# A change to a kernel

A Trainium2 kernel in raw Bass. Each change is traced through the code before it is run; then its result is given, and at the end why.

## The inputs

From the reference program:

~~~python
kernel_name = 'mk_macaron_d1_jaxref_r4_b288b8'
_drawn_inputs = setup_inputs
def setup_inputs(seed: int=0):
    np.random.seed(seed)
    _w = jnp.asarray
    def _L0_attn_setup():
        import jax, jax.numpy as jnp
        import numpy as np
        HIDDEN = 256
        HEADS = 16
        HEAD_DIM = HIDDEN // HEADS
        ROPE_BASE = 10000.0
        def _rope_cos_sin(seq_len, dim):
            inv_freq = 1.0 / ROPE_BASE ** (jnp.arange(0, dim, 2, dtype=jnp.float32) / dim)
            t = jnp.arange(seq_len, dtype=jnp.float32)
            freqs = jnp.einsum('i,j->ij', t, inv_freq)
            emb = jnp.concatenate([freqs, freqs], axis=-1)
            return (jnp.cos(emb), jnp.sin(emb))
        def _apply_rope(x, cos, sin):
            x1, x2 = (x[..., 0::2], x[..., 1::2])
            c = cos[..., :x1.shape[-1]]
            s = sin[..., :x1.shape[-1]]
            return jnp.concatenate([x1 * c - x2 * s, x1 * s + x2 * c], axis=-1)
        key = jax.random.key(seed)
        ks = jax.random.split(key, 9)
        B, S = (4, 512)
        lim = 1.0 / np.sqrt(HIDDEN)
        def lin(kw, kb):
            W = jax.random.uniform(kw, (HIDDEN, HIDDEN), jnp.float32, -lim, lim)
            b = jax.random.uniform(kb, (HIDDEN,), jnp.float32, -lim, lim)
            return (W, b)
        Wq, bq = lin(ks[0], ks[1])
        Wk, bk = lin(ks[2], ks[3])
        Wv, bv = lin(ks[4], ks[5])
        Wo, bo = lin(ks[6], ks[7])
        x = jax.random.normal(ks[8], (B, S, HIDDEN), jnp.float32)
        return {'x': x, 'Wq': Wq, 'bq': bq, 'Wk': Wk, 'bk': bk, 'Wv': Wv, 'bv': bv, 'Wo': Wo, 'bo': bo}
    _L0_attn_in = _L0_attn_setup()
    def _L0_ffn_setup():
        import jax, jax.numpy as jnp
        import numpy as np
        B, T, D, E, TOP_K = (4, 1024, 256, 8, 2)
        CAPACITY_FACTOR = 1.5
        key = jax.random.key(seed)
        k1, k2, k3 = jax.random.split(key, 3)
        x = jax.random.normal(k1, (B, T, D), dtype=jnp.float32)
        Wr = jax.random.normal(k2, (E, D), dtype=jnp.float32) * 0.02
        We = jax.random.normal(k3, (E, D, D), dtype=jnp.float32) * 0.02
        return {'x': x, 'Wr': Wr, 'We': We}
    _L0_ffn_in = _L0_ffn_setup()
    _d = {'L0_attn_x': _L0_attn_in['x'], 'L0_attn_Wq': _L0_attn_in['Wq'], 'L0_attn_bq': _L0_attn_in['bq'], 'L0_attn_Wk': _L0_attn_in['Wk'], 'L0_attn_bk': _L0_attn_in['bk'], 'L0_attn_Wv': _L0_attn_in['Wv'], 'L0_attn_bv': _L0_attn_in['bv'], 'L0_attn_Wo': _L0_attn_in['Wo'], 'L0_attn_bo': _L0_attn_in['bo'], 'L0_ffn_Wr': _L0_ffn_in['Wr'], 'L0_ffn_We': _L0_ffn_in['We']}
    _x0 = _d['L0_attn_x']
    _d['L0_attn_x'] = jax.random.normal(jax.random.fold_in(jax.random.key(seed), 1), (2, 4096, 256), dtype=_x0.dtype)
    del _x0
    return _d
def setup_inputs(seed=0):
    import zlib
    import numpy as np
    out = dict(_drawn_inputs(seed))
    spreads = {}
    factors = {'L0_attn_Wq': 8.0,
     'L0_attn_bq': 8.0,
     'L0_attn_Wk': 8.0,
     'L0_attn_bk': 8.0,
     'L0_attn_Wv': 6.153,
     'L0_attn_bv': 4.923,
     'L0_attn_bo': 3.107}
    for name, (base, spread) in spreads.items():
        noise = np.random.default_rng([zlib.crc32(name.encode()), seed]).standard_normal(out[name].shape)
        drawn = base * np.exp(spread * noise) if base else spread * noise
        out[name] = jnp.asarray(drawn.astype(out[name].dtype))
    for name, factor in factors.items():
        out[name] = (out[name] * factor).astype(out[name].dtype)
    return out
~~~

## The kernel

This version passes the check below. Parts that the changes do not touch are left out, as marked.

~~~python
import concourse.bass as bass
import numpy as np
from concourse import mybir
from collections import namedtuple
from contextlib import ExitStack
F32 = mybir.dt.float32
BF16 = mybir.dt.bfloat16
F32R = mybir.dt.float32r
ALU = mybir.AluOpType
ACT = mybir.ActivationFunctionType
AX = mybir.AxisListType
P = 128
B, S, D = 2, 4096, 256
H, HD = 16, 16
E, TOPK = 8, 2
CAP = int(S * TOPK / E * 1.5) + 1
EPS = 1e-5
NC = D // P
NT = B * S // P
TG = 4
GT = TG * P
NG = NT // TG
GB = NG // B
SCALE = HD ** -0.5
DMA = 16
def hold(eng, sem, value, tick):
    eng.wait_ge(sem, value)
    eng.sem_inc(tick, 1)
def loop(nc, eng, first, end):
    return nc.Fori(first, end, engines=bass.OrderedEngineSet([eng.engine]), hint_back_edge=True)
class Chain:
    def __init__(self, eng, sem, per_round, rounds_done):
        self.eng, self.sem, self.per_round, self.n = eng, sem, per_round, 0
        self.base = rounds_done * per_round if rounds_done is not None else 0
    def add(self, ins):
# ... lines 36 to 44 left out
def need(eng, sem, value):
    if not (isinstance(value, int) and value <= 0):
        eng.wait_ge(sem, value)
# ... lines 48 to 51 left out
def shared_tiles(nc, ctx):
    def sb(n, shape, dt=F32):
        return ctx.enter_context(nc.sbuf_tensor(f"sh_{n}", shape, dt))
# ... lines 55 to 57 left out
HALF = P // 2
BL = 32
PB = H // 2
ROWS = HD * len(TERMS)
QU = 512
TI = QU // P
CW = 1024
CQ = S // CW
RED = 2 * TI * CQ
def opening_tiles(nc, ctx):
    def sb(n, shape, dt=F32):
        return ctx.enter_context(nc.sbuf_tensor(f"at_{n}", shape, dt))
# ... lines 70 to 77 left out
        last = pe.matmul(bank[:, h * GT:(h + 1) * GT], q[rows, base + i * P:base + (i + 1) * P],
                         k[rows, c * CW + h * GT:c * CW + (h + 1) * GT], start=True, stop=True)
# ... lines 80 to 91 left out
def ahead_tiles(nc, ctx):
    def sb(n, shape, dt=F32):
        return ctx.enter_context(nc.sbuf_tensor(f"bk_{n}", shape, dt))
    def sem(n):
        return nc.alloc_semaphore(f"bk_{n}")
    return Ahead([sb(f"at{u}", [P, NC, GT]) for u in range(2)], [sb(f"rec{u}", [2 * H, GT], F32R) for u in range(2)],
                 [sb(f"x{u}", [P, TG, D]) for u in range(2)], sb("wo", [P, NC, D]), sb("bo", [P, D]), sb("bv", [P, NC, P]), sb("spread32", [2 * H, P]),
# ... lines 99 to 103 left out
def front_phase(nc, name, shared, opening, by_head, x, x1, weights, biases, consts, tables, parts, v_out):
# ... lines 105 to 116 left out
    NEWTON = 6
    with ExitStack() as ctx:
        def sb(n, shape, dt=F32):
            return ctx.enter_context(nc.sbuf_tensor(f"{name}_{n}", shape, dt))
        def ps(n, banks):
            return ctx.enter_context(nc.psum_tensor(f"{name}_{n}", [P, banks * GT], F32))
        def sem(n):
            return nc.alloc_semaphore(f"{name}_{n}")
        ident, wr, before, ones, order, weh, wel = shared
        before32, keep = sb("before32", [P, P]), sb("keep", [P, NG])
        wr8, lts = sb("wr8", [P, NC, E]), sb("lts", [P, P])
# ... lines 128 to 131 left out
        xn = [sb(f"xn{k}", [P, TG, D]) for k in range(2)]
        pq_in = xn[1][:, :, :].rearrange("p i d -> p (i d)").rearrange("p (c w f) -> p c w f", c=NC, w=4)
        xt = [sb(f"xt{k}", [P, NC, GT]) for k in range(2)]
        xh = [[sb(f"xh{k}{u}", [P, NC, GT], F32R) for u in range(2 - k)] for k in range(2)]
# ... lines 136 to 138 left out
        var, root, r0, r1, rs, nb = ([sb(f"{n}{k}", [P, TG]) for k in range(2)]
# ... lines 140 to 145 left out
        chosen, pre, run = sb("chosen", [P, TG, E], BF16), sb("pre", [P, TG, E], BF16), sb("run", [P, E])
        weight = [sb(f"weight{u}", [P, TG, E]) for u in range(2)]
# ... lines 148 to 151 left out
        rot = sb("rot", [P, 2, GT])
        pt = sb("parts", [P, 2, 2, 2, GT], F32R)
        vt = sb("v", [P, H, TG, HD])
        first = [ps("ps01", 2), ps("ps2z", 2), ps("pT", 2)]
        pe_s = [first[0][:, 0:GT], first[0][:, GT:2 * GT], first[1][:, 0:GT]]
# ... lines 157 to 166 stand in the diff
        s_a, s_var, s_root, s_nw = ([sem(f"{n}{k}") for k in range(2)] for n in ("stats", "var", "root", "newton"))
        s_xn, s_tr, s_ev, s_xl = ([sem(f"{n}{k}") for k in range(2)] for n in ("xn", "tr", "turned", "xlow"))
        s_lg, s_pk, s_sel, s_ro, s_gap, s_ex, s_w0 = (sem(n) for n in ("lg", "pick", "sel", "route", "gap", "exp", "w0"))
        s_ch, s_pp, s_rm, s_wt = (sem(n) for n in ("chosen", "pos", "room", "weight"))
        s_mm, s_ac = sem("mm"), sem("acc")
        s_qk, s_v, s_qe, s_vc = (sem(n) for n in ("qk", "v", "evac", "vadd"))
        s_mu, s_po, s_r, s_hi, s_lo = (sem(n) for n in ("mult", "pool", "rot", "hi", "lo"))
        s_pt, s_sv = [sem(f"ptout{w}") for w in range(2)], sem("vout")
        s_kp, s_ra = sem("keep"), sem("odds")
        s_tick = sem("tick")
        SPLIT = [(1, 0), (0, 1), (0, 0)]
        def iterations(eng, body, end=NG + 2):
# ... lines 179 to 187 left out
        with nc.Block() as block:
# ... lines 189 to 243 left out
            def _(pe):
                def turn(k, n):
# ... lines 246 to 251 left out
                    else:
                        pe.wait_ge(s_ev[0], n + 2)
                    for c in range(NC):
                        for i in range(TG):
                            last = pe.transpose(pT[c][:, i * P:(i + 1) * P],
# ... lines 257 to 263 stand in the diff
                                             start=(c == 0), stop=(c == NC - 1))
                    last.then_inc(s_lt, 1)
                def logits_turn(n):
                    need(pe, s_le, n + 1)
                    need(pe, s_sel, n)
                    pe.transpose(pl, lts[:, :], ident[:, :]).then_inc(s_lg, 1)
                def positions(n):
# ... lines 271 to 273 left out
                    pe.matmul(pp, ones[:, :], pre[:, :, :].rearrange("p i e -> p (i e)"), start=False, stop=True)\
                      .then_inc(s_pp, 1)
                def experts(g, u, start, end):
                    if start == 0:
                        need(pe, s_xl[0], g + 1)
                    for n in range(start, end):
# ... lines 280 to 285 left out
                        for t, (a, b) in enumerate(SPLIT):
                            for c in range(NC):
                                last = pe.matmul(pe_s[BANK[n]][:, :], (xh, xl)[a][0][u][:, c, i * P:(i + 1) * P],
# ... lines 289 to 315 stand in the diff
                router(0)
                logits_turn(0)
                pe.wait_ge(s_wl, 2)
                positions(0)
                def opening_products(start, end):
                    for n in range(start, end):
                        if n == 0:
                            pe.wait_ge(opening.s_ld, 4 * len(TERMS) * DMA)
                            pe.wait_ge(s_ac, NG * STEPS)
                            pe.wait_ge(s_rm, NG)
                        if n == LATE:
                            pe.wait_ge(s_ev[1], NG)
                        used = [m for m in range(n) if FIRST[m] == FIRST[n]]
                        if used:
                            pe.wait_ge(opening.s_max, used[-1] + 1)
                        max_products(pe, first[FIRST[n]], opening.q, opening.k, 0, n).then_inc(opening.s_first, 1)
# ... lines 332 to 346 stand in the diff
                        experts(g, u, 0, NP + 1)
                    if older:
                        values(g - 2)
# ... lines 350 to 376 left out
            def _(ac):
                def take_root(k, n):
                    need(ac, s_var[k], n + 1)
                    ac.activation(root[k][:, :], var[k][:, :], ACT.Sqrt).then_inc(s_root[k], 1)
                def normalise(k, n, src):
                    need(ac, s_nw[k], (n + 1) * NEWTON)
                    need(ac, s_tr[k], n)
                    for i in range(TG):
                        last = ac.activation(xn[k][:, i, :], src[:, i, :], ACT.Identity, bias=nb[k][:, i:i + 1],
                                             scale=rs[k][:, i:i + 1])
                    last.then_inc(s_xn[k], 1)
                def take_values(n):
                    need(ac, s_v, n + 1)
                    need(ac, s_sv, n * DMA)
                    for i in range(TG):
                        last = ac.activation(vt[:, :, i, :], pq[i // 2][:, (i % 2) * D:(i % 2 + 1) * D]
                                             .rearrange("p (h d) -> p h d", d=HD), ACT.Copy)
                    last.then_inc(s_vc, 1)
                def turned(k, n, u):
# ... lines 396 to 402 stand in the diff
                def evacuate(n, w):
                    need(ac, s_qk, n * 2 + (w + 1))
                    need(ac, s_r, n * 2 + (w - 1))
                    for h, dst in enumerate((ev, od)):
                        last = ac.activation(dst[w][:, :], pq[h][:, :], ACT.Identity, bias=bs[:, 2 * w + h:2 * w + h + 1],
                                             scale=SCALE if w == 0 else 1.0)
                    last.then_inc(s_qe, 1)
                def high(n, w):
                    need(ac, s_r, n * 2 + (w + 1))
                    need(ac, s_pt[w], n * (4 * DMA))
                    ac.activation(pt[:, 0, w, :, :], rot[:, :, :], ACT.Copy).then_inc(s_hi, 1)
                def exponential(n):
                    need(ac, s_gap, n + 1)
                    need(ac, s_wt, n)
                    ac.activation(ex[:, :], gap[:, :], ACT.Exp).then_inc(s_ex, 1)
# ... lines 418 to 420 left out
                ac.activation(weh[:, :, :, :].rearrange("p c e f -> p (c e f)"),
                              pt[:, :, :, :, :].bitcast(F32).rearrange("p n w h t -> p (n w h t)"), ACT.Copy).then_inc(s_wh, 1)
# ... lines 423 to 425 left out
                ac.activation(wvh[:, :, :], pv_in[:, :, :], ACT.Copy).then_inc(s_wh, 1)
                exponential(0)
                ac.activation(bs[:, 0:2], bqk[:, 0:2], ACT.Copy, scale=SCALE)
                ac.activation(bs[:, 2:4], bqk[:, 2:4], ACT.Copy).then_inc(s_wh, 1)
# ... lines 430 to 459 left out
            def _(ve):
# ... lines 461 to 470 left out
                def newton(k, n):
                    ve.wait_ge(s_root[k], n + 1)
                    need(ve, s_xn[k], n)
                    ch = Chain(ve, s_nw[k], NEWTON, n)
                    ch.step(ve.reciprocal(r0[k][:, :], root[k][:, :]))
                    ch.step(ve.tensor_tensor(r1[k][:, :], r0[k][:, :], r0[k][:, :], ALU.mult))
                    ch.step(ve.tensor_tensor(rs[k][:, :], r1[k][:, :], var[k][:, :], ALU.mult))
                    ch.step(ve.tensor_scalar(r1[k][:, :], rs[k][:, :], -0.5, 1.5, ALU.mult, ALU.add))
                    ch.step(ve.tensor_tensor(rs[k][:, :], r0[k][:, :], r1[k][:, :], ALU.mult))
                    ch.add(ve.scalar_tensor_tensor(out=nb[k][:, :], in0=mv[k][:, :, 0], scalar=-1.0, in1=rs[k][:, :],
                                                   op0=ALU.mult, op1=ALU.mult))
                    ch.close()
# ... lines 483 to 523 left out
                def room(n):
# ... lines 525 to 527 left out
                def odds(n):
# ... lines 529 to 633 left out
            def _(gp):
# ... lines 635 to 697 left out
                def products(n, u, w):
                    gp.tensor_tensor(ec[:, :], ev[w][:, :], cs[u][:, 0, :], ALU.mult)
                    gp.tensor_tensor(os_[:, :], od[w][:, :], cs[u][:, 1, :], ALU.mult).then_inc(s_mu, 1)
                def rotate(n, w):
# ... lines 702 to 705 left out
                    gp.tensor_tensor(rot[:, 1, :], es[:, :], oc[:, :], ALU.add).then_inc(s_r, 1)
                def low(n, w):
                    hold(gp, s_hi, n * 2 + (w + 1), s_tick)
                    gp.tensor_tensor(pt[:, 1, w, :, :], rot[:, :, :], pt[:, 0, w, :, :].bitcast(F32),
                                     ALU.subtract).then_inc(s_lo, 1)
                def turned(n, u, it, w):
                    turns(n, u, it, w)
                    products(n, u, w)
# ... lines 714 to 728 left out
    score, sums, before = [], [], []
# ... lines 730 to 741 left out
def attend_phase(nc, name, shared, opening, parts, v_in, out, rows_dram, ahead, late, sources, constants):
    NPAIR = B * H // 2
    SB = S // QU
    KT = S // P
# ... lines 746 to 749 left out
    LAG = 4
    TILES = 2 * KT
    COPY_AT = 2 * LAG
# ... lines 753 to 758 stand in the diff
    PIECES = 4
    LAST = NPAIR * SB - 1
    END_OUT = (NPAIR * SB + 2) * PIECES * DMA
    assert RED == KT and KT % NX == 0 and NX == 2 * LAG and LAG % 2 == 0 and SB == 8 and PB == 8 and AHEAD % 2 == 0
# ... lines 763 to 770 left out
    with ExitStack() as ctx:
        def sb(n, shape, dt=F32):
            return ctx.enter_context(nc.sbuf_tensor(f"{name}_{n}", shape, dt))
        def sem(n):
            return nc.alloc_semaphore(f"{name}_{n}")
        Q, K = [opening.q, sb("q1", [P, S], F32R)], [opening.k, sb("k1", [P, S], F32R)]
# ... lines 777 to 785 left out
        s_all = ctx.enter_context(nc.psum_tensor(f"{name}_s", [P, NS * QU], F32))
        ps = [s_all[:, k * QU:(k + 1) * QU] for k in range(NS)]
        pm = [ctx.enter_context(nc.psum_tensor(f"{name}_m{k}", [P, CW], F32)) for k in range(2)]
# ... lines 789 to 791 left out
        first = [pm[0], pm[1], s_all[:, 0:CW]]
        s_ld = [opening.s_ld, sem("load1")]
        s_lv = [opening.s_lv, sem("loadv1")]
        s_vh = sem("vh")
        s_one = sem("ones")
# ... lines 797 to 802 left out
        s_ch = sem("chain")
# ... lines 804 to 808 left out
        step = back_steps(shared, ahead, late, [late.xh], [late.xl], [pm[0][:, 0:GT], pm[0][:, GT:2 * GT]],
                          [pm[1][:, 0:GT], pm[1][:, GT:2 * GT]], pm[1][:, 0:GT])
        s_tick = sem("tick")
# ... lines 812 to 820 left out
        with nc.Block() as block:
            @block.sync
            def _(sp):
                def rows_of_max(p, sb_, v):
# ... lines 825 to 829 left out
                    for w in range(2):
                        for n in range(2):
                            row, c = HALF * w + ROWS + n, TQ * n + TI * w
                            sp.dma_start(
                                Q[p][row:row + 1, sb_ * QU:(sb_ + 1) * QU].bitcast(F32)
                                .rearrange("p (i b r) -> p i b r", b=P // BL, r=BL),
# ... lines 836 to 842 stand in the diff
                        if more and sb_ < 2 * len(TERMS):
                            hold(sp, s_s, k * (SB * TILES) + (sb_ * TILES + LOAD_AT * 2 + 1), s_tick)
                            load_term(sp, Q[1 - r], K[1 - r], s_ld[1 - r], parts, k + 1, sb_ % 2, sb_ // 2)
                            if sb_ == 0:
                                hold(sp, s_vh, k + 1, s_tick)
# ... lines 848 to 864 left out
                                sp.dma_start(out[:, bass.ds(head(k, w), 1), sb_ * QU + g * HQ:sb_ * QU + (g + 1) * HQ]
                                             .rearrange("d h s -> d (h s)"),
                                             O[t:t + HD + 1, 0:HQ]).then_inc(s_out, DMA)
# ... lines 868 to 891 stand in the diff
                        fill(1 - r, n + r)
                pairs(gp, pair)
                gp.memset(late.run[:, :], 0.0)
                gp.memset(late.keep[:, :], 1.0).then_inc(late.s_kp, 1)
                gp.wait_ge(late.s_kp, 1)
                for b in range(B):
                    last = gp.memset(late.keep[:, b * GB:b * GB + 1], 0.0)
                last.then_inc(late.s_kp, 1)
                gp.wait_ge(late.s_kp, 2)
                gp.wait_ge(s_s, LAST * TILES + 2)
                gp.wait_ge(late.s_bo, 1)
# ... lines 903 to 907 left out
            def _(pe):
                pe.sem_inc(s_pv, LAG - 1)
                pe.sem_inc(s_s, 1)
                def max_chunk(n, h, p, base, v):
                    m, w = n // 2, n % 2
                    i, c = m // CQ, m % CQ
                    if h == 0:
                        pe.wait_ge(s_mr, v * RED + (n + 1))
# ... lines 916 to 921 left out
                def find(j, h, r, sb_, u, more, loaded):
                    ahead = sb_ + 1 + (j + AHEAD) // RED
# ... lines 924 to 946 left out
                def unit(p, sb_, u, more, loaded, start=0, end=KT):
                    if start == 0:
                        pe.wait_ge(s_mq, u * (4 * DMA) + 4 * DMA)
                    for j in range(start, end):
                        for h in range(2):
                            find(j, h, p, sb_, u, more, loaded)
                            score(2 * j + h, p, sb_, u)
                        if j < LAG:
                            old = KT + j - LAG
                            pe.wait_ge(s_e, u * TILES + (scored(u - 1, old) - TILES + E0))
                            times_v(banks[FROM[sb_]], p if sb_ else 1 - p, old, False, j == LAG - 1)
                        else:
                            pe.wait_ge(s_e, u * TILES + (max(scored(u, j - LAG), COPY_AT if j == LAG else 0) + E0))
                            times_v(banks[SUM[sb_]], p, j - LAG, j == LAG, False)
                pe.sem_inc(s_m, RED)
                for n in range(AHEAD):
# ... lines 963 to 969 stand in the diff
                    loaded = s_ld[1 - r], (n + r) * (LOADS * DMA) + LOADS * DMA
                    for sb_ in range(SB if more else SB - 1):
                        unit(r, sb_, k * SB + sb_, more, loaded)
                def last_unit(start, end):
                    unit(1, SB - 1, LAST, False, None, start, end)
                pairs(pe, pair)
                last_unit(0, 1)
                pe.wait_ge(s_mr, 2 + NPAIR * SB * RED)
                pe.wait_ge(ahead.s_c, 4 * DMA)
                for c in range(NC):
                    last = pe.matmul(pm[0][:, GT:GT + D], ahead.bv[:, c, :], ahead.wo[:, c, :], start=(c == 0), stop=(c == NC - 1))
                last.then_inc(late.s_bv, 1)
                last_unit(1, 6)
                step.spread_out(pe, 0, 0, 0)
                last_unit(6, 8)
                pe.wait_ge(late.s_bo, 1)
# ... lines 986 to 1003 stand in the diff
                    old = KT + j - LAG
                    pe.wait_ge(s_e, NPAIR * SB * TILES + (scored(LAST, old) - TILES + E0))
                    times_v(banks[SUM[SB - 1]], 1, old, False, j == LAG - 1)
            @block.scalar
            def _(ac):
# ... lines 1009 to 1011 left out
                def take_output(u, sb_):
                    ac.wait_ge(s_pv, u * KT + 2 * LAG)
                    ac.wait_ge(s_out, u * (PIECES * DMA) + PIECES * DMA)
                    ac.activation(O[:, 0:HQ], banks[FROM[sb_]][:, 0:HQ], ACT.Copy).then_inc(s_cp, 1)
                def unit(u, sb_, start=0, end=KT):
                    for t in range(2 * start, 2 * end):
                        j, w = place(u, t)
                        if t % 4 == 0:
                            ac.wait_ge(s_pv, u * KT + (t // 2 + 1 - NX + 2 * LAG + 1))
                        ac.wait_ge(s_s, u * TILES + (t + 2))
                        ac.activation(Ex[j % NX][w][:, :], banks[SCORE[sb_][t]], ACT.Exp).then_inc(s_e, 1)
                        if t == COPY_AT - 1:
                            take_output(u, sb_)
                LOOP = 4
                assert all(SCORE[k] == SCORE[k + LOOP] and FROM[k] == FROM[k + LOOP] for k in range(SB - LOOP))
                with loop(nc, ac, 0, NPAIR * SB // LOOP - 1) as k:
                    for sb_ in range(LOOP):
                        unit(k * LOOP + sb_, sb_)
                for sb_ in range(LOOP - 1):
# ... lines 1031 to 1041 stand in the diff
            @block.vector
            def _(ve):
                ve.sem_inc(s_mr, 2 + RED)
                ve.sem_inc(s_out, 2 * PIECES * DMA)
# ... lines 1046 to 1049 left out
                ve.memset(mx[1][:, :, :], 0.0).then_inc(s_ch, 1)
                def find_max(k, v, u):
                    m, w = k // 2, k % 2
                    ve.wait_ge(s_m, v * RED + (k + 1))
# ... lines 1054 to 1058 left out
                def negated(v, u):
                    ve.wait_ge(s_ch, v * CH + 1)
                    ve.wait_ge(s_mr, v * RED + 2)
                    ve.tensor_reduce(out=nm[:, :], in_=mx[u][:, :, :], op=ALU.max, axis=AX.X, negate=True)\
                      .then_inc(s_ch, 1)
                def split(n, v):
                    ve.wait_ge(s_ch, v * CH + (n + 2))
                    high, low = m2[:, 0:TQ], m2[:, TQ:2 * TQ]
                    if n == 0:
                        ve.wait_ge(s_m2, v + 1)
                        ve.tensor_copy(high, nm[:, :]).then_inc(s_ch, 1)
                    if n == 1:
                        ve.tensor_tensor(low, nm[:, :], high.bitcast(F32), ALU.subtract).then_inc(s_ch, 1)
# ... lines 1072 to 1074 left out
                def unit(v, u):
                    for k in range(RED):
                        find_max(k, v, u)
                        if k == 0:
                            negated(v, 1 - u)
                        elif k <= CH:
                            split(k - 1, v)
# ... lines 1082 to 1091 left out
                invert_sums(ve, ahead, 0)
                ve.wait_ge(s_s, LAST * TILES + 2)
                ve.wait_ge(late.s_bv, 1)
                ve.tensor_tensor(ahead.bo[:, :], ahead.bo[:, :], pm[0][:, GT:GT + D], ALU.add).then_inc(late.s_bo, 1)
                step.normalise_heads(ve, 0, 0, 0)
# ... lines 1097 to 1104 stand in the diff
                    step.add_residual(ve, 1, 1, j)
                step.odds(ve, 0)
                step.room(ve, 0)
# ... lines 1108 to 1124 left out
def invert_sums(ve, t, b):
# ... lines 1126 to 1134 left out
    ve.tensor_tensor(low[:, :], t.recs[b][:, :], high[:, :].bitcast(F32), ALU.subtract).then_inc(t.s_all, 1)
# ... lines 1136 to 1145 left out
def fetch_reciprocals_ahead(sp, t, sources, tick):
    _, _, reciprocals, _, store = sources
    hold(sp, t.s_all, 4, tick)
    for dst, src in store(t.split[0], 0):
        sp.dma_start(dst, src).then_inc(t.s_rd, DMA)
    hold(sp, t.s_rd, 2 * GB * DMA, tick)
    for u in range(2):
# ... lines 1153 to 1159 stand in the diff
    for c in range(NC):
        sp.dma_start(t.at[u][:, c, :], attended(g, c)).then_inc(t.s_at[u], DMA)
    sp.dma_start(t.rec[u][:, :].bitcast(F32), reciprocals(g)).then_inc(t.s_rec[u], DMA)
    hold(sp, late.s_xb, g - 1, late.s_tick)
    sp.dma_start(t.x[u][:, :, :], residual(g)).then_inc(t.s_x[u], DMA)
def late_wide(nc):
    with ExitStack() as room:
        def sb(n, shape, dt=F32):
            return room.enter_context(nc.sbuf_tensor(f"bk_{n}", shape, dt))
        return [sb("an", [P, NC, GT]), sb("xb", [P, TG, D]), [sb(f"y{u}", [P, TG, D]) for u in range(2)], sb("xn", [P, TG, D]),
                sb("xt", [P, NC, GT]), sb("xh0", [P, NC, GT], F32R), sb("xl0", [P, NC, GT], F32R)]
def late_tiles(nc, ctx, wide):
    def sb(n, shape, dt=F32):
        return ctx.enter_context(nc.sbuf_tensor(f"bk_{n}", shape, dt))
    narrow = [sb("stats", [P, TG, 6]), sb("mv", [P, TG, 2]), *(sb(n, [P, TG]) for n in ("var", "root", "r0", "r1", "rs", "nb")),
              *(sb(n, [P, TG, E]) for n in ("t1", "t2", "left", "a0", "a1", "mask")),
              [sb(f"sel{j}", [P, TG, E]) for j in range(TOPK)], [sb(f"top{j}", [P, TG]) for j in range(TOPK)],
              *(sb(n, [P, TG]) for n in ("rank", "gap", "ex", "den", "w0", "w1")),
              sb("chosen", [P, TG, E], BF16), sb("pre", [P, TG, E], BF16), sb("run", [P, E]),
              [sb(f"weight{u}", [P, TG, E]) for u in range(2)]]
# ... lines 1180 to 1186 stand in the diff
def back_steps(shared, ahead, late, xh, xl, py, pT, pz):
    PICKS = 11
    ROUTE = 7
    NEWTON = 6
    ident, wr, before, ones, order = shared[:5]
    at, rec, xg, wo, bo_sb, spread = ahead.at, ahead.rec, ahead.x, ahead.wo, ahead.bo, ahead.spread
    s_at, s_rec, s_x = ahead.s_at, ahead.s_rec, ahead.s_x
# ... lines 1194 to 1200 stand in the diff
        need(pe, s_y, n * 2 - 1)
        pe.matmul(py[0][:, :], spread[:, :], rec[u][:, :], start=True, stop=True).then_inc(s_pr, 1)
    def project(pe, n, first=0, end=TG):
        if first == 0:
            need(pe, s_an, n + 1)
# ... lines 1206 to 1210 left out
        if end == TG:
            last.then_inc(s_py, 1)
    def turn(pe, n):
        need(pe, s_xn, n + 1)
        need(pe, s_ev, n)
        for c in range(NC):
            for i in range(TG):
# ... lines 1218 to 1224 stand in the diff
                                 start=(c == 0), stop=(c == NC - 1))
        last.then_inc(s_lt, 1)
    def logits_turn(pe, n):
        need(pe, s_le, n + 1)
        need(pe, s_sel, n)
        pe.transpose(pl, lts[:, :], ident[:, :]).then_inc(s_lg, 1)
    def positions(pe, n):
        need(pe, s_ch, n + 1)
        need(pe, s_rm, n)
        pe.matmul(pp, before[:, :], chosen[:, :, :].rearrange("p i e -> p (i e)"), start=True, stop=False)
        pe.matmul(pp, ones[:, :], pre[:, :, :].rearrange("p i e -> p (i e)"), start=False, stop=True)\
# ... lines 1236 to 1242 stand in the diff
        for i in range(TG):
            last = ac.activation(xn[:, i, :], src[:, i, :], ACT.Identity, bias=nb[:, i:i + 1], scale=rs[:, i:i + 1])
        last.then_inc(s_xn, 1)
    def turned(ac, n, u):
# ... lines 1247 to 1253 stand in the diff
    def exponential(ac, n):
        need(ac, s_gap, n + 1)
        need(ac, s_wt, n)
        ac.activation(ex[:, :], gap[:, :], ACT.Exp).then_inc(s_ex, 1)
    def normalise_heads(ve, n, u, it):
        ve.wait_ge(s_at[u], it * (2 * DMA) + 2 * DMA)
        ve.wait_ge(s_pr, n + 1)
# ... lines 1261 to 1263 left out
        last.then_inc(s_an, 1)
    def add_residual(ve, n, u, k):
        if k == 0:
            ve.wait_ge(s_py, n + 1)
            ve.wait_ge(s_xb, n + 1)
        ve.tensor_tensor(y[u][:, 2 * k:2 * k + 2, :].rearrange("p i d -> p (i d)"), py[k][:, :],
                         xb[:, 2 * k:2 * k + 2, :].rearrange("p i d -> p (i d)"), ALU.add).then_inc(s_y, 1)
    def statistics(ve, n, src):
# ... lines 1272 to 1274 left out
        last.then_inc(s_a, 1)
        hold(ve, s_a, n * 2 + 1, s_tick)
        for i in range(TG):
            last = ve.bn_aggr(mv[:, i, :], stats[:, i, :])
        last.then_inc(s_a, 1)
# ... lines 1280 to 1286 stand in the diff
        ch.step(ve.tensor_tensor(r1[:, :], r0[:, :], r0[:, :], ALU.mult))
        ch.step(ve.tensor_tensor(rs[:, :], r1[:, :], var[:, :], ALU.mult))
        ch.step(ve.tensor_scalar(r1[:, :], rs[:, :], -0.5, 1.5, ALU.mult, ALU.add))
        ch.step(ve.tensor_tensor(rs[:, :], r0[:, :], r1[:, :], ALU.mult))
        ch.add(ve.scalar_tensor_tensor(out=nb[:, :], in0=mv[:, :, 0], scalar=-1.0, in1=rs[:, :],
                                       op0=ALU.mult, op1=ALU.mult))
        ch.close()
    def over_e(ap):
        return ap.unsqueeze(2).to_broadcast([P, TG, E])
    def copy_logits(ve, n):
        ve.wait_ge(s_lt, n + 1)
        ve.tensor_copy(lts[:, :], lt).then_inc(s_le, 1)
    def pick(ve, n):
        ve.wait_ge(s_lg, n + 1)
# ... lines 1301 to 1317 left out
        ve.sem_inc(s_sel, 1)
    def room(ve, n):
        ve.wait_ge(s_pp, n + 1)
        ve.tensor_scalar(mask[:, :, :].rearrange("p i e -> p (i e)"), pp, float(CAP), 0.5,
                         ALU.is_lt, ALU.mult).then_inc(s_rm, 1)
    def odds(ve, n):
        ve.wait_ge(s_ex, n + 1)
# ... lines 1325 to 1328 left out
    def biased(gp, n, u, it):
# ... lines 1330 to 1334 left out
        last.then_inc(s_xb, 1)
# ... lines 1336 to 1364 left out
def back_phase(nc, name, shared, ahead, late, sources, attended_out, out):
# ... lines 1366 to 1372 left out
    with ExitStack() as ctx:
        def sb(n, shape, dt=F32):
            return ctx.enter_context(nc.sbuf_tensor(f"{name}_{n}", shape, dt))
        def ps(n):
            return ctx.enter_context(nc.psum_tensor(f"{name}_{n}", [P, GT], F32))
        def sem(n):
            return nc.alloc_semaphore(f"{name}_{n}")
        weh, wel = shared.weh, shared.wel
        sums, split, s_sum, s_all, s_rd = ahead.sums, ahead.split, ahead.s_sum, ahead.s_all, ahead.s_rd
        y, weight = late.y, late.weight
        s_an, s_xb, s_xl, s_wt, s_tick = late.s_an, late.s_xb, late.s_xl, late.s_wt, late.s_tick
        xh, xl = [late.xh, sb("xh1", [P, NC, GT], F32R)], [late.xl, sb("xl1", [P, NC, GT], F32R)]
        acc, acb = [sb(f"acc{u}", [P, TG, D]) for u in range(2)], sb("acb", [P, 2, D])
        anh, anl = sb("anh", [P, NC, GT], F32R), sb("anl", [P, NC, GT], F32R)
        woh, wol = sb("woh", [P, NC, D], F32R), sb("wol", [P, NC, D], F32R)
        pe_s = [ps(f"ps{k}") for k in range(NB)]
        pT = [ps(f"pT{c}") for c in range(NC)]
        py = [ps(f"py{k}") for k in range(2)]
        pz = ps("pz")
        step = back_steps(shared, ahead, late, xh, xl, py, pT, pz)
        s_st = [sem(f"st{u}") for u in range(2)]
        s_mm, s_ac = sem("mm"), sem("acc")
        s_wo, s_ah, s_al = sem("wosplit"), sem("headshigh"), sem("headslow")
# ... lines 1396 to 1406 left out
        with nc.Block() as block:
# ... lines 1408 to 1427 left out
            def _(pe):
# ... lines 1429 to 1444 left out
                def project(n, first, end):
                    if first == 0:
                        pe.wait_ge(s_al, n - 1)
                        pe.wait_ge(late.s_y, n * 2)
                    for i in range(first, end):
                        for t, (a, b) in enumerate(SPLIT):
                            for c in range(NC):
                                last = pe.matmul(py[i // 2][:, (i % 2) * D:(i % 2 + 1) * D], (anh, anl)[a][:, c, i * P:(i + 1) * P],
                                                 (woh, wol)[b][:, c, :], start=(t == 0 and c == 0),
# ... lines 1454 to 1460 stand in the diff
                        step.spread_out(pe, g + 2, u, it + 1)
                    experts(g, u, 1, 0, NP)
                    if runs(g, 1):
                        step.turn(pe, g + 1)
# ... lines 1465 to 1470 stand in the diff
                        step.logits_turn(pe, g + 1)
                    if runs(g, 2):
                        project(g + 2, TG // 2, TG)
# ... lines 1474 to 1479 left out
            def _(ac):
                def heads_high(n):
                    ac.wait_ge(s_an, n + 1)
                    ac.wait_ge(late.s_py, n)
                    ac.activation(anh[:, :, :], late.an[:, :, :], ACT.Copy).then_inc(s_ah, 1)
                ac.activation(woh[:, :, :], ahead.wo[:, :, :], ACT.Copy).then_inc(s_wo, 1)
# ... lines 1486 to 1496 left out
            def _(ve):
                def combine(g, u, it, i, first=0, end=E):
# ... lines 1499 to 1501 left out
                    for e in range(first, end):
# ... lines 1503 to 1509 left out
                        ve.scalar_tensor_tensor(
                            out=dst, in0=pe_s[BANK[i * NP + e // EP]][:, (e % EP) * D:(e % EP + 1) * D],
                            scalar=weight[u][:, i, e:e + 1], in1=src, op0=ALU.mult, op1=ALU.add).then_inc(s_ac, 1)
# ... lines 1513 to 1540 left out
                iterations(ve, body)
            @block.gpsimd
            def _(gp):
# ... lines 1544 to 1553 stand in the diff
                    if runs(g, 1):
                        step.lower(gp, g + 1, 1 - u)
                        step.route(gp, g + 1, 1 - u)
                iterations(gp, body)
def program(nc, x, w, c, out):
# ... lines 1559 to 1571 left out
    with ExitStack() as ctx:
# ... lines 1573 to 1577 left out
        ahead = ahead_tiles(nc, ctx)
        late = late_tiles(nc, ctx, wide)
# ... lines 1580 to 1597 left out
def kernel(L0_attn_x, L0_attn_Wq, L0_attn_bq, L0_attn_Wk, L0_attn_bk, L0_attn_Wv, L0_attn_bv,
# ... lines 1599 to 1603 left out
    def halves(W):
# ... lines 1605 to 1629 left out
~~~

## The check

Each version is built for the chip and then run in the instruction-level simulator with its race detector on. The run must end, and the outputs must be finite and agree with the reference within bounds. A version can fail by a data race, a semaphore race, a deadlock, NaN or inf, wrong values, a read of memory that it has not written, or a refusal by the build. The simulator fills memory that was never written with NaN and refuses most reads of bytes that still belong to an earlier tile.

## Change 1, to the kernel above

~~~diff
--- before.py
+++ after.py
@@ -157,10 +157,10 @@
         pz = first[1][:, GT:2 * GT]
         pT = [first[2][:, c * GT:(c + 1) * GT] for c in range(NC)]
         pq = [ps(f"pq{k}", 1) for k in range(2)]
-        LATE = 9
+        LATE = 6
         FIRST = [n % 2 if n < LATE else (n - LATE + 2) % 3 for n in range(RED)]
         pl, lt, pp = pz[:, 0:P], pz[:, P:2 * P], pz[:, D:D + TG * E]
-        s_lt, s_le, s_wr = sem("lt"), sem("le"), sem("wr")
+        s_lt, s_le, s_wr, s_xt = sem("lt"), sem("le"), sem("wr"), sem("xt")
         s_c, s_w, s_wh, s_wl, s_k = sem("const"), sem("weights"), sem("whigh"), sem("wlow"), sem("small")
         s_x, s_st = [sem(f"x{u}") for u in range(2)], [sem(f"st{u}") for u in range(2)]
         s_cs = [sem(f"cs{u}") for u in range(2)]
@@ -257,7 +257,7 @@
                                                 xn[k][:, i, c * P:(c + 1) * P], ident[:, :])
                     last.then_inc(s_tr[k], 1)
                 def router(n):
-                    need(pe, s_ev[0], n + 1)
+                    need(pe, s_xt, n + 1)
                     for c in range(NC):
                         for i in range(TG):
                             last = pe.matmul(lt[STRIP * i:STRIP * (i + 1), :], wr[:, c, :], xt[0][:, c, i * P:(i + 1) * P],
@@ -289,27 +289,31 @@
                                                  (weh, wel)[b][:, c, EP * k:EP * (k + 1), :].rearrange("p e f -> p (e f)"),
                                                  start=(t == 0 and c == 0), stop=(t == len(SPLIT) - 1 and c == NC - 1))
                         last.then_inc(s_mm, 1)
-                def rotary(n, w):
-                    if w == 0:
-                        need(pe, s_xl[1], n + 1)
-                        need(pe, s_vc, n)
-                    else:
-                        need(pe, s_qe, n * 2 + 1)
-                    for h in range(2):
+                def rotary(n, w, halves=(0, 1)):
+                    if halves[0] == 0:
+                        if w == 0:
+                            need(pe, s_xl[1], n + 1)
+                            need(pe, s_vc, n)
+                        else:
+                            need(pe, s_qe, n * 2 + 1)
+                    for h in halves:
                         for t, (a, b) in enumerate(SPLIT):
                             for c in range(NC):
                                 last = pe.matmul(pq[h][:, :], (wqh, wql)[b][:, c, 2 * w + h, :], (xh, xl)[a][1][0][:, c, :],
                                                  start=(t == 0 and c == 0), stop=(t == len(SPLIT) - 1 and c == NC - 1))
-                    last.then_inc(s_qk, 1)
-                def values(n):
-                    need(pe, s_qe, n * 2 + 2)
-                    for i in range(TG):
+                    if halves[-1] == 1:
+                        last.then_inc(s_qk, 1)
+                def values(n, first=0, end=TG):
+                    if first == 0:
+                        need(pe, s_qe, n * 2 + 2)
+                    for i in range(first, end):
                         for t, (a, b) in enumerate(SPLIT):
                             for c in range(NC):
                                 last = pe.matmul(pq[i // 2][:, (i % 2) * D:(i % 2 + 1) * D],
                                                  (xh, xl)[a][1][0][:, c, i * P:(i + 1) * P], (wvh, wvl)[b][:, c, :],
                                                  start=(t == 0 and c == 0), stop=(t == len(SPLIT) - 1 and c == NC - 1))
-                    last.then_inc(s_v, 1)
+                    if end == TG:
+                        last.then_inc(s_v, 1)
                 pe.wait_ge(s_c, 4 * DMA)
                 turn(0, 0)
                 pe.wait_ge(s_wr, 2)
@@ -332,15 +336,21 @@
                 def tail(n):
                     opening_products(0, 2)
                     values(n - 1)
-                    opening_products(2, 3)
+                    opening_products(2, 4)
                     turn(1, n)
-                    opening_products(3, 12)
-                    rotary(n, 0)
-                    opening_products(12, 16)
-                    rotary(n, 1)
-                    opening_products(16, 20)
-                    values(n)
-                    opening_products(20, RED)
+                    opening_products(4, 9)
+                    rotary(n, 0, (0,))
+                    opening_products(9, 11)
+                    rotary(n, 0, (1,))
+                    opening_products(11, 14)
+                    rotary(n, 1, (0,))
+                    opening_products(14, 16)
+                    rotary(n, 1, (1,))
+                    opening_products(16, 19)
+                    values(n, 0, 2)
+                    opening_products(19, 21)
+                    values(n, 2)
+                    opening_products(21, RED)
                 def body(g, u, it):
                     here, after, before_, older = (runs(g, d) for d in (0, 1, -1, -2))
                     if here:
@@ -396,7 +406,9 @@
                     need(ac, s_tr[k], n + 1)
                     need(ac, s_xl[k], n)
                     for c in range(NC):
-                        ac.activation(xt[k][:, c, :], pT[c][:, :], ACT.Copy)
+                        last = ac.activation(xt[k][:, c, :], pT[c][:, :], ACT.Copy)
+                    if k == 0:
+                        last.then_inc(s_xt, 1)
                     for c in range(NC):
                         last = ac.activation(xh[k][u][:, c, :], pT[c][:, :], ACT.Copy)
                     last.then_inc(s_ev[k], 1)
@@ -753,6 +765,7 @@
     HQ = QU // 2
     E0 = 8
     AHEAD = 12
+    NEWTON = 6
     W = 32
     CH = 3
     LOAD_AT = 6
@@ -836,7 +849,7 @@
                                 src[:, c:c + TI, :].rearrange("b i r -> i b r").unsqueeze(0)).then_inc(s_mq, DMA)
                     hold(sp, s_mq, v * (4 * DMA) + 4 * DMA, s_tick)
                 rows_of_max(0, 0, 0)
-                hold(sp, s_one, 2, s_tick)
+                hold(sp, s_one, 4, s_tick)
                 def pair(r, k, n, more):
                     for sb_ in range(SB):
                         u = k * SB + sb_
@@ -868,24 +881,25 @@
                 pairs(sp, pair)
             @block.gpsimd
             def _(gp):
-                for w in range(2):
-                    gp.memset(K[1][HALF * w + BL:HALF * (w + 1), :].bitcast(F32), 1.0).then_inc(s_one, 1)
-                    gp.wait_ge(s_one, w + 1)
                 for p in range(NB):
                     gp.memset(V[p][:, :, :, :], 0.0)
                 for j in range(NX - LAG, NX):
                     for w in range(2):
                         last = gp.memset(Ex[j][w][:, :], 1.0)
                 last.then_inc(s_one, 1)
-                gp.wait_ge(s_one, 3)
+                gp.wait_ge(s_one, 1)
                 for p in range(NB):
                     last = gp.memset(V[p][:, :, :, HD:HD + 1], 1.0)
                 last.then_inc(s_one, 1)
-                gp.wait_ge(s_one, 4)
+                gp.wait_ge(s_one, 2)
                 def fill(p, n):
                     hold(gp, s_lv[p], n * (2 * DMA) + 2 * DMA, s_tick)
                     gp.tensor_copy(V[p][:, :, :, 0:HD], vst[p][:, :, :, :]).then_inc(s_vh, 1)
                 fill(0, 0)
+                gp.wait_ge(s_vh, 1)
+                for w in range(2):
+                    gp.memset(K[1][HALF * w + BL:HALF * (w + 1), :].bitcast(F32), 1.0).then_inc(s_one, 1)
+                    gp.wait_ge(s_one, w + 3)
                 def pair(r, k, n, more):
                     if more:
                         hold(gp, s_pv, k * (SB * KT) + (LAG + LAG), s_tick)
@@ -963,7 +977,7 @@
                     if n >= len(first):
                         pe.wait_ge(s_mr, 2 + RED + n - len(first) + 1)
                     max_products(pe, first[(n - AHEAD + 2) % len(first)], Q[0], K[0], QU, n).then_inc(s_m, 1)
-                pe.wait_ge(s_one, 4)
+                pe.wait_ge(s_one, 2)
                 times_v(banks[FROM[0]], 1, KT - 1, True, False)
                 def pair(r, k, n, more):
                     hold(pe, s_vh, k + 1, s_tick)
@@ -986,18 +1000,19 @@
                 for i in range(TG):
                     step.project(pe, 0, i, i + 1)
                     last_unit(8 + i, 9 + i)
-                last_unit(12, 15)
+                last_unit(12, 14)
                 step.spread_out(pe, 1, 1, 0)
-                last_unit(15, 21)
+                last_unit(14, 19)
                 step.turn(pe, 0)
-                last_unit(21, 24)
+                last_unit(19, 23)
+                pe.wait_ge(late.s_ev, 1)
                 step.router(pe, 0)
-                last_unit(24, 25)
+                last_unit(23, 24)
                 step.logits_turn(pe, 0)
                 for i in range(TG):
                     step.project(pe, 1, i, i + 1)
-                    last_unit(25 + i, 26 + i)
-                last_unit(29, 31)
+                    last_unit(24 + i, 25 + i)
+                last_unit(28, 31)
                 step.positions(pe, 0)
                 last_unit(31, KT)
                 for j in range(LAG):
@@ -1031,11 +1046,7 @@
                     unit(LAST - LOOP + 1 + sb_, sb_)
                 unit(LAST, SB - 1, 0, 16)
                 step.take_root(ac, 0)
-                unit(LAST, SB - 1, 16, 18)
-                step.normalise(ac, 0, late.y[0])
-                unit(LAST, SB - 1, 18, 22)
-                step.turned(ac, 0, 0)
-                unit(LAST, SB - 1, 22, 28)
+                unit(LAST, SB - 1, 16, 28)
                 step.exponential(ac, 0)
                 unit(LAST, SB - 1, 28)
                 take_output(NPAIR * SB, 0)
@@ -1097,8 +1108,20 @@
                 for j in range(2):
                     step.add_residual(ve, 0, 0, j)
                 step.statistics(ve, 0, late.y[0])
+                step.newton(ve, 0)
+                ve.wait_ge(late.s_nw, NEWTON)
+                for i in range(TG):
+                    last = ve.tensor_scalar(late.xn[:, i, :], late.y[0][:, i, :], late.rs[:, i:i + 1], late.nb[:, i:i + 1],
+                                            ALU.mult, ALU.add)
+                last.then_inc(late.s_xn, 1)
                 step.normalise_heads(ve, 1, 1, 0)
-                step.newton(ve, 0)
+                ve.wait_ge(late.s_tr, 1)
+                for c in range(NC):
+                    last = ve.tensor_copy(late.xt[:, c, :], pm[1][:, c * GT:(c + 1) * GT])
+                last.then_inc(late.s_xt, 1)
+                for c in range(NC):
+                    last = ve.tensor_copy(late.xh[:, c, :], pm[1][:, c * GT:(c + 1) * GT])
+                last.then_inc(late.s_ev, 1)
                 step.copy_logits(ve, 0)
                 step.pick(ve, 0)
                 for j in range(2):
@@ -1153,7 +1176,7 @@
         sp.dma_start(t.rec[u][:, :].bitcast(F32), reciprocals(u)).then_inc(t.s_rec[u], DMA)
 Late = namedtuple("Late", "keep an xb y xn xt xh xl stats mv var root r0 r1 rs nb t1 t2 left a0 a1 mask "
                           "sel top rank gap ex den w0 w1 chosen pre run weight "
-                          "s_pr s_an s_py s_xb s_y s_a s_var s_root s_nw s_xn s_tr s_ev s_xl s_lg s_pk s_sel s_ro s_gap s_ex s_w0 s_ch s_pp s_rm s_wt s_kp s_ra s_bv s_bo s_tick s_lt s_le lts")
+                          "s_pr s_an s_py s_xb s_y s_a s_var s_root s_nw s_xn s_tr s_ev s_xl s_lg s_pk s_sel s_ro s_gap s_ex s_w0 s_ch s_pp s_rm s_wt s_kp s_ra s_bv s_bo s_tick s_lt s_le s_xt lts")
 def fetch_group(sp, t, late, sources, g, u):
     attended, residual, reciprocals, _, _ = sources
     hold(sp, late.s_an, g - 1, late.s_tick)
@@ -1180,7 +1203,7 @@
     sems = [nc.alloc_semaphore(f"bk_{n}") for n in (
         "spread", "an", "proj", "xb", "y", "stats", "var", "root", "newton", "xn",
         "tr", "turned", "xlow", "lg", "pick", "sel", "route", "gap", "exp", "w0",
-        "chosen", "pos", "room", "weight", "keep", "odds", "vbias", "bias", "tick", "lt", "le")]
+        "chosen", "pos", "room", "weight", "keep", "odds", "vbias", "bias", "tick", "lt", "le", "xt")]
     return Late(sb("keep", [P, NG]), *wide, *narrow, *sems, sb("lts", [P, P]))
 BackSteps = namedtuple("BackSteps", "spread_out project turn router logits_turn positions take_root normalise turned exponential normalise_heads "
                                     "add_residual statistics newton copy_logits pick room odds biased lower route weigh")
@@ -1194,7 +1217,7 @@
     (keep, an, xb, y, xn, xt, _, _, stats, mv, var, root, r0, r1, rs, nb,
      t1, t2, left, a0, a1, mask, sel, top, rank, gap, ex, den, w0, w1, chosen, pre, run, weight,
      s_pr, s_an, s_py, s_xb, s_y, s_a, s_var, s_root, s_nw, s_xn, s_tr, s_ev, s_xl, s_lg, s_pk,
-     s_sel, s_ro, s_gap, s_ex, s_w0, s_ch, s_pp, s_rm, s_wt, s_kp, s_ra, s_bv, s_bo, s_tick, s_lt, s_le, lts) = late
+     s_sel, s_ro, s_gap, s_ex, s_w0, s_ch, s_pp, s_rm, s_wt, s_kp, s_ra, s_bv, s_bo, s_tick, s_lt, s_le, s_xt, lts) = late
     pl, lt, pp = pz[:, 0:P], pz[:, P:2 * P], pz[:, D:D + TG * E]
     def spread_out(pe, n, u, it):
         pe.wait_ge(s_rec[u], it * DMA + DMA)
@@ -1218,7 +1241,7 @@
                 last = pe.transpose(pT[c][:, i * P:(i + 1) * P], xn[:, i, c * P:(c + 1) * P], ident[:, :])
         last.then_inc(s_tr, 1)
     def router(pe, n):
-        need(pe, s_ev, n + 1)
+        need(pe, s_xt, n + 1)
         for c in range(NC):
             for i in range(TG):
                 last = pe.matmul(lt[STRIP * i:STRIP * (i + 1), :], wr[:, c, :], xt[:, c, i * P:(i + 1) * P],
@@ -1236,7 +1259,9 @@
           .then_inc(s_pp, 1)
     def take_root(ac, n):
         need(ac, s_var, n + 1)
-        ac.activation(root[:, :], var[:, :], ACT.Sqrt).then_inc(s_root, 1)
+        ac.activation(root[:, :], var[:, :], ACT.Ln).then_inc(s_root, 1)
+        need(ac, s_root, n * 2 + 1)
+        ac.activation(root[:, :], root[:, :], ACT.Exp, scale=0.5).then_inc(s_root, 1)
     def normalise(ac, n, src):
         need(ac, s_nw, (n + 1) * NEWTON)
         need(ac, s_tr, n)
@@ -1247,7 +1272,8 @@
         need(ac, s_tr, n + 1)
         need(ac, s_xl, n)
         for c in range(NC):
-            ac.activation(xt[:, c, :], pT[c][:, :], ACT.Copy)
+            last = ac.activation(xt[:, c, :], pT[c][:, :], ACT.Copy)
+        last.then_inc(s_xt, 1)
         for c in range(NC):
             last = ac.activation(xh[u][:, c, :], pT[c][:, :], ACT.Copy)
         last.then_inc(s_ev, 1)
@@ -1280,7 +1306,7 @@
         ve.wait_ge(s_a, n * 2 + 2)
         ve.tensor_scalar(var[:, :], mv[:, :, 1], EPS, None, ALU.add).then_inc(s_var, 1)
     def newton(ve, n):
-        ve.wait_ge(s_root, n + 1)
+        ve.wait_ge(s_root, n * 2 + 2)
         need(ve, s_xn, n)
         ch = Chain(ve, s_nw, NEWTON, n)
         ch.step(ve.reciprocal(r0[:, :], root[:, :]))
@@ -1454,7 +1480,6 @@
                                                  stop=(t == len(SPLIT) - 1 and c == NC - 1))
                     if end == TG:
                         last.then_inc(late.s_py, 1)
-                pe.wait_ge(s_wo, 2)
                 def body(g, u, it):
                     experts(g, u, 0, 0, NP)
                     if runs(g, 2):
@@ -1465,6 +1490,8 @@
                     experts(g, u, 2, 0, NP // 2)
                     if runs(g, 1):
                         step.router(pe, g + 1)
+                    if isinstance(g, int) and g == 0:
+                        pe.wait_ge(s_wo, 2)
                     if runs(g, 2):
                         project(g + 2, 0, TG // 2)
                     if runs(g, 1):
@@ -1544,10 +1571,11 @@
                 def heads_low(n):
                     hold(gp, s_ah, n - 1, s_tick)
                     gp.tensor_tensor(anl[:, :, :], late.an[:, :, :], anh[:, :, :].bitcast(F32), ALU.subtract).then_inc(s_al, 1)
-                gp.wait_ge(s_wo, 1)
-                gp.tensor_tensor(wol[:, :, :], ahead.wo[:, :, :], woh[:, :, :].bitcast(F32), ALU.subtract).then_inc(s_wo, 1)
                 def body(g, u, it):
                     step.weigh(gp, g, u)
+                    if isinstance(g, int) and g == 0:
+                        gp.wait_ge(s_wo, 1)
+                        gp.tensor_tensor(wol[:, :, :], ahead.wo[:, :, :], woh[:, :, :].bitcast(F32), ALU.subtract).then_inc(s_wo, 1)
                     if runs(g, 2):
                         step.biased(gp, g + 2, u, it + 1)
                         heads_low(g + 2)
~~~

### Trace

1. The hunks, in order.
- Front tiles: `LATE` 9→6, which reshapes `FIRST`; new semaphore `s_xt`.
- Front `router`: waits on `s_xt` instead of `s_ev[0]`.
- Front `rotary`/`values`: split into halves, with waits and increments made conditional.
- Front `tail`: opening products re-interleaved.
- Front `turned`: increments `s_xt` for k=0.
- Attend: `NEWTON = 6`; the `s_one` order changes (V and Ex first, K[1] last); PE waits for 2, sp for 4.
- Attend PE: last unit re-sliced, with a new `late.s_ev` wait.
- Attend ACT: `normalise` and `turned` removed. Attend vector: both added, and `newton` moved earlier.
- `Late`: field and semaphore `s_xt`.
- Back steps: `router` on `s_xt`; `take_root` becomes Ln then Exp; `newton` waits for `n * 2 + 2`; `turned` increments `s_xt`.
- Back phase: the `s_wo` wait and the `wol` subtract move into the body at g == 0.

2. `FIRST`, with RED = 2·4·4 = 32. n=0..5 alternate first[0] and first[1]; n=6 takes first[2], n=7 first[0], n=8 first[1], n=31 (27%3) first[0]. At n=7 `used` is 0,2,4, so PE waits for `opening.s_max` 5. Only first[2] is new early: it is pT, last read by `turned(1, NG-1)`. `if n == LATE: pe.wait_ge(s_ev[1], NG)` now fires at n=6, inside `opening_products(4, 9)`, after `turn(1, n)` has issued. ACT needs that turn and nothing later from PE in the printed lines. Bank and order hold.

3. Tail ranges: 0-2, 2-4, 4-9, 9-11, 11-14, 14-16, 16-19, 19-21, 21-32; every product appears once. Product 3 now precedes `turn(1, n)` and waits for `s_max` 2, which of the products needs 0 and 1 only. The vector side of this tail is left out.

4. Halves. `rotary(n,0,(0,))` waits for `s_xl[1]` and `s_vc`; half 1 follows on PE in order, so pq[1] is covered by the same waits. `s_qk` increments only when `halves[-1] == 1`, once per w, and `evacuate` waits `n * 2 + (w + 1)`: counts agree. `values(n, 0, 2)` waits for `s_qe`; `values(n, 2)` increments `s_v` as end == TG. Default calls behave as before.

5. Front `router` on `s_xt`. The increment sits on the second xt copy; ACT is strict FIFO. Could dropping the `s_ev[0]` wait let `turn(0, 1)` overwrite pT while ACT still copies xh? The k=1 branch waits explicitly for `s_ev[0]` n+2. For k=0 the lines are left out, but `body` runs `experts(g, u, 0, NP + 1)` first, whose `need(pe, s_xl[0], g + 1)` follows the low-part subtraction, which consumes xh. The router output sits in pz, another bank than pT. That path holds.

6. `s_one`. gp: Ex memsets increment to 1, wait 1; V ones increment to 2, wait 2; `fill(0, 0)`, wait `s_vh` 1; K[1] halves increment to 3 and 4, each waited. PE needs Ex and V, so 2 is the right count. sp holds for 4 before any `load_term` into K[1], and PE reads K[1] after `s_ld[1]`, so the ones reach PE transitively. Could `fill(0, 0)` wait on a load that sp issues only after 4? It waits on `opening.s_lv`. The printed sp lines show no first V load, only `rows_of_max(0, 0, 0)` before the hold; the opening semaphore belongs to the previous phase. No cycle is visible.

7. Vector normalisation. `newton` makes six increments of `s_nw`, and `ve.wait_ge(late.s_nw, NEWTON)` is exactly that, so rs and nb have landed. `tensor_scalar` takes two [P,1] fp32 scalars (the Trainium skill requires equal dtype for two pointer scalars; they match), with y·rs + nb the same formula as the activation. `late.s_xn` goes to 1 before `turn` waits for it. Writes to possibly aliased wide tiles follow `ve.wait_ge(s_s, LAST * TILES + 2)` on the same engine.

8. Vector turn. pT is pm[1][:, 0:512] and [:, 512:1024]; the copies read `c * GT` slices after `s_tr` 1. Each operand is a single PSUM input with SBUF output; xh is F32R, as in `split`'s `high`. pz shares the bank pm[1][:, 0:512], so router after only `s_xt` would collide with the xh copy. The Trainium skill says same bank and quadrant access by two engines is an error. The added `pe.wait_ge(late.s_ev, 1)` stands before `step.router(pe, 0)`, and `s_ev` is on the last copy.

9. Deadlock in the last unit. PE: `spread_out(1)` after j=13 needs `s_y` 1, from `add_residual(0)`, which needs `s_py` 1 from j≤11. Vector: statistics gives `s_var`; newton waits `s_root` 2; ACT reaches `take_root` after t=31, which needs scores through j=15. Those lie in `last_unit(14, 19)`, before `turn(0)`. PE's scores at j=18 wait on exponentials through t=34, so past `take_root`, whose `s_var` needs nothing from PE after `project(0)`. The vector then needs `s_pr` 2, already issued, and `s_tr` 1 from `turn`. No cycle.

10. Further on: router after j=22, logits after j=23, then `project(1)` needing `s_an` 2, which the vector gives before its `s_tr` wait. ACT stops at t=56 for `s_gap`, which derives from the pick after `s_lg`; PE issued that at j=23. `positions` stays before j=31. Slices 0..32 are contiguous: 14, 19, 23, 24, 28, 31, 32.

11. `take_root`: Ln increments to 2n+1, same-engine wait, Exp(0.5·) to 2n+2; newton waits 2n+2. exp(0.5·ln var) is sqrt(var), and var includes EPS, so Ln is finite; a Newton step refines it. Only ACT increments `s_root`, each increment after the previous was waited for.

12. Back `s_xt`: attend makes it 1, `turned(1)` makes it 2, `router(1)` waits 2. pT reuse is still held by `need(pe, s_ev, n)` in `turn`, and pz is a separate bank there. The semaphore tuple order, "lt", "le", "xt" against `s_lt s_le s_xt lts`, matches. A semaphore named bk_xt beside tensor bk_xt repeats the existing bk_xn pattern.

13. `wol`. gp: `weigh(0)`, then wait `s_wo` 1 (ACT copies woh before its body), subtract, increment to 2. PE waits for 2 before `project(g + 2, 0, TG // 2)`, the first reader of woh and wol. `step.weigh(gp, 0)` depends on odds from attend, so no cycle. The guard `isinstance(g, int) and g == 0` takes effect only if the first trip is a Python int. `iterations` of the back phase is left out; with a symbolic first trip `wol` would never be written. No printed line shows that, so the verdict does not rest on it.

14. Weighing: the riskiest new access is the router writing the bank that the vector still reads for xh, closed by `pe.wait_ge(late.s_ev, 1)`. The remaining doubt is the unseen back-phase peeling, which would give uninitialised reads. The forecast is that the version passes.

Verdict before the run: it passes the check (chance of passing: 77 in 100).

### Result

The version passed the check. It also gave the right result on a Trainium2 chip.

## Why change 1 passed

A near version failed with a data race:

~~~text
PsumBankConflict: PSUM bank conflict (core 0): PE WRITE(at_m1) and the earlier DVE READ(at_m1) both use PSUM bank 5, partitions 0-31, and nothing orders them: the earlier instruction is DVE instruction #6031 and engine PE is only synchronized with DVE instructions through #6030.
Prior Instruction I-23647 : DVE TensorCopy out=[dt.float32r@bk_xh0_set:[[1024, 128], [1, 512]]] in=[dt.float32@at_m1_set:[[1024, 128], [1, 512]]] 
[cut]
~~~

From that version to this one:

~~~diff
--- before.py
+++ after.py
@@ -1006,4 +1006,5 @@
                 step.turn(pe, 0)
                 last_unit(19, 23)
+                pe.wait_ge(late.s_ev, 1)
                 step.router(pe, 0)
                 last_unit(23, 24)
~~~

The most fragile place is the end of the attend phase, where `pz` is `pm[1][:, 0:GT]`. The router writes `lt`, inside that bank, while the vector engine copies `pm[1]` twice: first into `late.xt`, incrementing `s_xt`, then into `late.xh`, incrementing `s_ev`. The change makes `router` wait only for `need(pe, s_xt, n + 1)`, which the first pair of copies satisfies. The old router waited for `s_ev`, after all copies. Here `pe.wait_ge(late.s_ev, 1)`, placed before `step.router(pe, 0)`, restores that order.

The near version differs only by lacking this line. Its message names the fault: a PE write to `at_m1` against DVE instruction #6031, a TensorCopy from `at_m1` into `bk_xh0`, both in PSUM bank 5, with PE synchronized only through #6030. #6030 is likely the last `xt` copy, which carries the `s_xt` increment.

The deciding rule is on the Trainium skill's PSUM page: two engines must not touch one bank and quadrant together, even at different addresses. The message enforces it. In the front and back phases `pz` and `pT` lie in different banks, so `s_xt` alone does not create this conflict there.

The trace in hindsight. The forecast was right. Step 8 decided it: it saw that `pz` shares the first bank of `pm[1]`, predicted the collision with the `xh` copy under `s_xt` alone, and named the closing wait. The near version's message shows exactly that pair. Step 5 rested partly on left-out lines: the placement of `turn(0, ...)`, its waits for k=0 and the low-part subtraction. Step 6 left the first V load unseen, and step 13 the back phase's `iterations`; the passing run settles that neither produced a fault in the simulator. The chip run gave the right result as well. Recounted: `used[-1] + 1` is 5 at n=7, newton makes six increments, and the slices reach `KT` = 32 without a gap.

To carry over. When a wait is moved to an earlier semaphore, list every later access to the same PSUM bank by the other engine, reads and writes alike, including those at other addresses. Do this in each phase that calls the shared step, because the bank assignment may differ.
